# A change to a kernel

A Trainium2 kernel in Tile for eight cores. Each change is traced through the code before it is run; then its result is given, and at the end why.

## The inputs

From the reference program:

~~~python
kernel_name = 'mk_perceiver_d1_seqx_r4_191c13'
~~~

The reference program's inputs, by name, type and shape, before any split over the cores:

~~~text
x: bfloat16 [128, 32, 1024]
ctx_1024: bfloat16 [128, 257, 256]
mask_SxS2_ff0: bfloat16 [32, 257]
L0_attn_Lambda_ri: bfloat16 [64, 2]
L0_attn_p_ri: bfloat16 [64, 2]
L0_attn_q_ri: bfloat16 [64, 2]
L0_attn_Vc_ri: bfloat16 [64, 64, 2]
L0_attn_Ct_ri: bfloat16 [1, 64, 2]
L0_attn_Bp: bfloat16 [64, 1]
L0_attn_D: bfloat16 [1]
L0_attn_log_step: bfloat16 [1]
L0_ffn_A_w: bfloat16 [512, 1024]
L0_ffn_B_w: bfloat16 [1024, 512]
L0_ffn_Wq_w: bfloat16 [16, 1024]
L0_ffn_keys: bfloat16 [64, 16]
~~~

## The kernel

This version passes the check below. Parts that the changes do not touch are left out, as marked.

~~~python
import numpy as np
import ml_dtypes
import concourse.bass as bass
import concourse.tile as tile
from concourse import mybir
from concourse.kernels.custom_comms.operand import DstId, get_peer_info, remote_transfer
from concourse.libnrt import PhysicalAddress
A = mybir.AluOpType
F = mybir.ActivationFunctionType
AX = mybir.AxisListType
f32 = mybir.dt.float32
bf16 = mybir.dt.bfloat16
PSUM = bass.MemoryType.PSUM
NB = 16
NT = 4
EPS = 1e-5
def input_shard_spec():
    c = ("core_a", "core_b", "hbm")
    return {"x": (c, None, None), "ctx_1024": (c, None, None)}
def _consts():
    p = np.arange(128)
    ident = np.eye(128)
# ... lines 23 to 25 left out
    for bi in range(4):
# ... lines 27 to 50 left out
def kernel(tc, ins, outs):
    nc = tc.nc
    V, S, T, G = nc.vector, nc.scalar, nc.tensor, nc.gpsimd
# ... lines 54 to 57 left out
    cf_d = nc.inline_tensor(cf_np, name="const_f")
    from contextlib import ExitStack
    with ExitStack() as es:
        sb1 = es.enter_context(tc.tile_pool(name="sb1", bufs=1))
        sb2 = es.enter_context(tc.tile_pool(name="sb2", bufs=2))
        sb3 = es.enter_context(tc.tile_pool(name="sb3", bufs=3))
        psc = es.enter_context(tc.tile_pool(name="psc", bufs=2, space=PSUM))
        pmm = es.enter_context(tc.tile_pool(name="pmm", bufs=1, space=PSUM))
        pff = es.enter_context(tc.tile_pool(name="pff", bufs=1, space=PSUM))
        p1 = es.enter_context(tc.tile_pool(name="p1", bufs=1, space=PSUM))
        dr = es.enter_context(tc.tile_pool(name="dr", bufs=1, space=bass.MemoryType.DRAM))
        every = sb1.tile([128, 7, NT, 1024], bf16, name="every")
        xf = x[:, :, :].flatten_outer_dims()
        xt = [sb1.tile([128, 1024], bf16, name=f"x{t}") for t in range(NT)]
        cn = []
        def load_ctx(t, parts, extra=None):
            c = sb1.tile([128, 4, 2, 256], bf16, name=f"ctx{t}", tag="cx", bufs=3)
            cn.append(c)
            n = 4 // parts
            for i in range(parts):
                nc.sync.dma_start(
                    out=c[:, i * n:(i + 1) * n].rearrange("p b c f -> p b (c f)"),
                    in_=ctx[t * 4 + i * n:t * 4 + (i + 1) * n, 0:256, :].rearrange("b (p c) f -> p b (c f)", c=2))
                if extra is not None and i == 0:
                    nc.sync.dma_start(out=extra[:], in_=mask[:, :].unsqueeze(0).broadcast_to([4, 32, 257]))
        prm_b = sb1.tile([64, 6], bf16, name="prm_b")
        lam_b = sb1.tile([64, 2], bf16, name="lam_b")
        vc_b = sb1.tile([64, 64, 2], bf16, name="vc_b")
        bp_b = sb1.tile([64, 64], bf16, name="bp_b")
        ls_b = sb1.tile([64, 1], bf16, name="ls_b")
        d_b = sb1.tile([1, 1], bf16, name="d_b")
        cb = sb1.tile([128, 768], bf16, name="cb")
        cf = sb1.tile([128, 1672], f32, name="cf")
        warm = sb1.tile([1, 1], f32, name="warm")
        V.memset(warm[:], 0.0)
        v256 = sb1.tile([32, NT, 33], bf16, name="v256")
        V.memset(v256[:], 1.0)
        ctl = sb1.tile([NB, 256], bf16, name="ctl")
        nc.scalar.dma_start(out=xt[0][:, 512:1024], in_=xf[0:128, 512:1024])
        S.activation(warm[:], warm[:], F.Exp)
        nhalf = sb1.tile([128, 1], f32, name="nhalf")
        V.memset(nhalf[:], -0.5)
        mrep = sb1.tile([128, 257], bf16, name="mrep")
# ... lines 101 to 112 left out
        def load_v256(eng, t):
            eng.dma_start(
                out=v256[:, t, 0:32],
                in_=ctx[t * 4:t * 4 + 4, 256, :].rearrange("b (g d) -> b g d", d=32))
        load_v256(nc.gpsimd, 0)
        ident = cb[:, 0:128]
# ... lines 119 to 121 left out
        a_n = sb1.tile([128, 4, 1024], bf16, name="a_n")
        b_n = sb1.tile([128, 8, 512], bf16, name="b_n")
        wq = sb1.tile([16, 1024], bf16, name="wq")
        ky = sb1.tile([64, 16], bf16, name="ky")
# ... lines 126 to 138 left out
        v33 = [sb1.tile([128, 4, 2, 8, 33], bf16, name=f"v33_{t}") for t in range(2)]
        for t in range(2):
            V.memset(v33[t][:, :, :, :, 32:33], 1.0)
        ones = sb1.tile([128, 1], bf16, name="ones")
        V.memset(ones[:], 1.0)
        mz = sb1.tile([128, 32], bf16, name="mz")
        V.memset(mz[:], 0.0)
        mrows = [sb1.tile([128, 128], bf16, name=f"mrow{i}") for i in range(2)]
        for m in mrows:
            V.memset(m[:], 0.0)
        crow = sb1.tile([128, 1024], bf16, name="crow")
        V.memset(crow[:], 0.0)
        k256 = sb1.tile([128, 2, NB], bf16, name="k256")
        def tail_keys():
            V.tensor_copy(mz[0:32, :], mrep[0:32, 256:257].broadcast_to([32, 32]))
            ptl = p1.tile([128, 2, NB], bf16, name="ptl", tag="tr")
            for h in range(2):
                T.transpose(ptl[:, h], ctl[:, h * 128:(h + 1) * 128], ident[0:NB, 0:NB])
            V.tensor_copy(k256[:], ptl[:])
        kd = sb1.tile([128, NT, 4, 2, 32], bf16, name="kd")
        vd = sb1.tile([32, 2, 4, 8, 33], bf16, name="vd")
        def tails_k(t):
            for h in range(2):
                (V if t == 0 else G).tensor_tensor(
                    kd[:, t, :, h, :], indk[:, :, h, :],
                    k256[:, h, t * 4:t * 4 + 4].unsqueeze(2).broadcast_to([128, 4, 32]), A.mult)
        def tails_v(t):
            G.tensor_tensor(
                vd[:, t % 2].rearrange("p b g e -> p (b g) e"),
                ident[0:32, 0:32].unsqueeze(2).broadcast_to([32, 32, 33]),
                v256[:, t, :].unsqueeze(1).broadcast_to([32, 32, 33]), A.mult)
        def rstd_of(mv, name, scale=1.0):
            ve = sb3.tile([128, 2], f32, name=name, tag="rstd")
            if scale == 1.0:
                V.tensor_scalar(ve[:, 0:1], mv[:, 1:2], EPS, None, A.add)
            else:
                V.tensor_scalar(ve[:, 0:1], mv[:, 1:2], EPS, scale, A.add, A.mult)
            G.tensor_tensor(ve[:, 1:2], ve[:, 0:1], nhalf[:], A.pow)
            return ve[:, 1:2]
        def stats(src, name):
            st = sb3.tile([128, 2, 6], f32, name=name + "s", tag="bst")
            for i in range(2):
                V.bn_stats(st[:, i], src[:, i * 512:(i + 1) * 512])
            mv = sb3.tile([128, 2], f32, name=name + "m", tag="bmv")
            V.bn_aggr(mv[:], st[:])
            return mv
        rcs = sb1.tile([128, 16, 8], f32, name="rcs")
        xp, qT, et, kT, ex, an, x1T = {}, {}, {}, {}, {}, {}, {}
        qs = {}
        def q_stats(t):
            mv = stats(xt[t], f"q{t}")
            rs = rstd_of(mv, f"qr{t}", 32.0)
            xp[t] = sb2.tile([128, 2, 4, 4, 32], bf16, name="xp", bufs=3)
            for h in range(2):
                (V if t == 0 else G).tensor_copy(xp[t][:, h], xt[t][:, h * 512:(h + 1) * 512].rearrange("p (g r d) -> p r g d", g=4, r=4))
            qs[t] = (mv, rs)
        def q_norm(t):
            mv, rs = qs[t]
            qn = sb2.tile([128, 1024], bf16, name="qn", bufs=1)
            V.tensor_scalar(qn[:], xp[t][:].rearrange("p h r g d -> p (h r g d)"), mv[:, 0:1], rs, A.subtract, A.mult)
            qs[t] = qn
        def q_trans(t):
            pq = p1.tile([128, 2, 4, 128], bf16, name="pq", tag="tr")
            qv = qs[t][:].rearrange("p (h r k) -> p h r k", h=2, r=4)
            for h in range(2):
                for r in range(4):
                    T.transpose(pq[:, h, r], qv[:, h, r], ident)
            qT[t] = sb2.tile([128, 2, 4, 128], bf16, name="qT")
            V.tensor_copy(qT[t][:], pq[:])
        def q_tail(t, safe=False):
            pe = p1.tile([32, 128], f32, name="pe", tag="tr")
# ... lines 210 to 218 left out
            et[t] = sb2.tile([32, 128], bf16, name="et")
            S.activation(et[t][:], pe[:], F.Exp)
        def keys(i):
            t, bi = divmod(i, 4)
            pk = p1.tile([128, 2, 256], bf16, name="pk", tag="tr")
            for h in range(2):
                for c in range(2):
                    T.transpose(pk[:, h, c * 128:(c + 1) * 128], cn[t][:, bi, c, h * 128:(h + 1) * 128], ident)
            kT[i] = sb2.tile([128, 2, 256], bf16, name="kT", bufs=3)
            V.tensor_copy(kT[i][:], pk[:])
        def vals(i):
            t, bi = divmod(i, 4)
            G.tensor_copy(v33[t % 2][:, bi, :, :, 0:32], cn[t][:, bi].rearrange("p c (g d) -> p c g d", d=32))
        pss = {}
        def scores(i, safe=False):
            t, bi = divmod(i, 4)
            ps = [psc.tile([128, 2, 2, 2, 128], f32, name="ps") for _ in range(2)]
# ... lines 236 to 256 left out
        def expo(i, gp):
            e = sb3.tile([128, 2, 2, 2, 128], bf16, name="e", bufs=4)
            S.activation(e[:], pss[i][gp][:], F.Exp)
            ex[i, gp] = e
        nmT = {}
        place = select = None
        def max_setup():
            nonlocal place, select
            place = sb1.tile([8, 56], bf16, name="place")
            V.memset(place[:], 0.0)
            V.tensor_copy(place[:, 24:32], ident[0:8, 0:8])
            select = sb1.tile([128, 8, 128], bf16, name="select", tag="s4a")
            V.tensor_copy(select[:], ident[:, 0:8].unsqueeze(2).broadcast_to([128, 8, 128]))
        def maxes(i):
            t, bi = divmod(i, 4)
            qb = sb1.tile([128, 2, 4, 32], bf16, name="qb", tag="s4b")
            V.tensor_copy(qb[:], qT[t][:, :, :, bi * 32:bi * 32 + 32])
            m8 = sb1.tile([128, 8], f32, name="m8", tag="s4c")
            for h in range(2):
                for g in range(4):
                    lo = 32 * g
                    pm = p1.tile([128, 257], f32, name="pmax", tag="pv")
# ... lines 279 to 289 left out
            mb = sb1.tile([128, 8], bf16, name="m8b", tag="s4d")
            V.tensor_scalar(mb[:], m8[:], -1.0, None, A.mult)
            pt = p1.tile([8, 128], bf16, name="pmt", tag="tr")
            T.transpose(pt[:], mb[:], ident)
            nmT[i] = sb1.tile([128, 128], bf16, name=f"nmT{bi}", tag=f"nmT{bi}")
# ... lines 295 to 297 left out
        def values(i, gp):
            t, bi = divmod(i, 4)
            if gp == 0:
                pv = pvs[i] = p1.tile([128, 8, 33], f32, name="pv", tag="pv")
# ... lines 302 to 314 left out
            an[i] = sb1.tile([128, 8, 32], bf16, name=f"an{bi}", tag=f"an{bi}", bufs=2)
            V.tensor_tensor(an[i][:], pv[:, :, 0:32], rc.unsqueeze(2).broadcast_to([128, 8, 32]), A.mult)
        toep = sb1.tile([128, 1024], bf16, name="toep")
        def s4_gen():
# ... lines 319 to 323 left out
            eye2 = sb1.tile([64, 128], f32, name="eye2")
            G.tensor_copy(eye2[:].rearrange("p (c j) -> p c j", c=2),
                          ident[0:64, 0:64].unsqueeze(1).broadcast_to([64, 2, 64]))
            w = sb1.tile([64, 128], f32, name="s4w")
            G.tensor_tensor(w[:].rearrange("p (c j) -> p c j", c=2),
                            vc_b[:].rearrange("p j c -> p c j"),
                            bp_b[:].unsqueeze(1).broadcast_to([64, 2, 64]), A.mult)
            X = sb1.tile([64, 2, 2], f32, name="s4X")
            Y = sb1.tile([64, 2, 2], f32, name="s4Y")
# ... lines 333 to 335 left out
            prm = sb1.tile([64, 20], f32, name="prm")
            t1 = sb1.tile([64, 2, 2, 2], f32, name="s4t1")
            t2 = sb1.tile([64, 2, 2, 2], f32, name="s4t2")
# ... lines 339 to 349 left out
            ex = sb1.tile([64, 1], f32, name="s4ex")
# ... lines 351 to 353 left out
            kpad = dr.tile([1, 1536], bf16, name="kpad")
            nc.sync.dma_start(out=kpad[:, 0:512], in_=crow[1:2, 0:512])
            pp = pmm.tile([128, 19], f32, name="pp", tag="mm")
            T.matmul(pp[:], lhsT=eye2[:], rhs=prm[:, 0:19], start=True, stop=True)
            pm = sb1.tile([128, 19], f32, name="pm")
            V.tensor_copy(pm[:], pp[:])
            a = sb1.tile([128, 512], f32, name="s4a")
            b = sb1.tile([128, 512], f32, name="s4b")
            c = sb1.tile([128, 512], f32, name="s4c")
            d = sb1.tile([128, 512], f32, name="s4d")
# ... lines 364 to 371 left out
            ts = sb1.tile([128, 8, 8], f32, name="s4ts")
            pt = [pmm.tile([128, 4, 8], f32, name="pt0", tag="mm"), pff.tile([128, 4, 8], f32, name="pt1", tag="ff")]
            def recip(q):
                cols = slice(q * 128, (q + 1) * 128)
                V.reciprocal(c[:, cols], d[:, cols])
                G.tensor_tensor(a[:, cols], a[:, cols], c[:, cols], A.mult)
                G.tensor_tensor(b[:, cols], b[:, cols], c[:, cols], A.mult)
            def fold(q):
                for ab, part in ((a, slice(0, 8)), (b, slice(8, 16))):
                    for h in range(2):
                        lo = 64 * h
                        T.matmul(pt[h][:, q, :], lhsT=ab[lo:lo + 64, q * 128:(q + 1) * 128], rhs=pm[lo:lo + 64, part],
                                 start=(q == 0 and ab is a), stop=(q == 3 and ab is b), skip_group_check=True)
# ... lines 385 to 399 left out
            z = sb1.tile([128, 12, 8], f32, name="s4z")
            ar = sb1.tile([128, 2, 8], f32, name="s4ar")
            def tx(i):
                return ts[:, :, 2 * i:2 * i + 2].rearrange("p o c -> p c o")
            def both(v):
                return v.unsqueeze(1).broadcast_to([128, 2, 8])
            def m(o, p, q, op=A.mult):
                G.tensor_tensor(o, p, q, op)
# ... lines 408 to 423 left out
            pb = sb1.tile([128, 16, 16], f32, name="s4pb")
# ... lines 425 to 427 left out
            bs = sb1.tile([128, 16], f32, name="s4bs")
            V.tensor_reduce(bs[:], pb[:], AX.X, A.add)
            pkk = pmm.tile([128, 8], f32, name="pkk", tag="mm")
            T.matmul(pkk[:], lhsT=dc, rhs=bs[:, 0:8], start=True, stop=False)
            T.matmul(pkk[:], lhsT=ds, rhs=bs[:, 8:16], start=False, stop=True)
            ks = sb1.tile([128, 8], f32, name="ks")
            V.tensor_copy(ks[:], pkk[:])
            V.tensor_tensor(ks[0:1, 0:1], ks[0:1, 0:1], d_b[:], A.add)
            kb = sb1.tile([128, 8], bf16, name="kb")
# ... lines 437 to 439 left out
            hank = sb1.tile([128, 1024], bf16, name="hank", tag="s4d")
# ... lines 441 to 443 left out
            cs = sb1.tile([128, 4, 8], f32, name="cs")
# ... lines 445 to 449 left out
            pc = pmm.tile([128, 1], f32, name="pc", tag="mm")
            T.matmul(pc[:], lhsT=tri, rhs=cs[:, 3, 7:8], start=True, stop=True)
            cr = sb1.tile([128, 1], f32, name="cr")
            V.tensor_copy(cr[:], pc[:])
            crb = sb1.tile([128, 8], bf16, name="crb")
            V.tensor_scalar(crb[:], cs[:, 3], cr[:], None, A.add)
            nc.sync.dma_start(out=crow[0:1, :].rearrange("a (p e) -> a p e", e=8), in_=crb[:])
            for h in range(2):
                ph = (p1 if h else pmm).tile([128, 512], f32, name="ph", tag="tr" if h else "mm")
                T.matmul(ph[:], lhsT=flip, rhs=hank[:, h * 512:(h + 1) * 512], start=True, stop=True)
                (S.copy if h else V.tensor_copy)(toep[:, h * 512:(h + 1) * 512], ph[:])
        def conv(po, lhs, h, last=True, part=None):
            n = 0 if part != 1 else 1
            for hh in range(h + 1) if part is None else (part,):
                for r in range(4):
                    off = 512 * (h - hh) - 32 * r
                    if off >= 0:
                        o, w = po[:, :], toep[:, off:off + 512]
                    else:
                        o, w = po[:, -off:512], toep[:, 0:512 + off]
                    T.matmul(o, lhsT=lhs(hh, r), rhs=w, start=(n == 0), stop=(last and hh == h and r == 3),
                             skip_group_check=True)
                    n += 1
        aT = sb1.tile([128, 8, 512], bf16, name="aT")
        bT = sb1.tile([128, 4, 1024], bf16, name="bT")
        wT = sb1.tile([128, 8, 64], bf16, name="wT")
        def weights_gen():
            ac = a_n
            am = sb1.tile([128, 8], f32, name="am")
            def centre(j):
                S.activation(aT[:, 2 * j:2 * j + 2, :].rearrange("p a b -> p (a b)"), a_n[:, j], F.Copy, scale=-1.0 / 1024, accum_out=am[:, j:j + 1])
            def b_part(j):
                pw = pff.tile([128, 8, 128], bf16, name="pw2", tag="ff")
                for i in range(8):
                    T.transpose(pw[:, i], b_n[:, i, j * 128:(j + 1) * 128], ident)
                V.tensor_scalar(bT[:, j, :], pw[:].rearrange("p j n -> p (j n)"), 2.0, None, A.mult)
            def shift(j):
                V.tensor_scalar(ac[:, j], a_n[:, j], am[:, j:j + 1], None, A.add)
            def a_part(m2, copy):
                pw = pff.tile([128, 2, 4, 128], bf16, name="pw", tag="ff")
                for i in range(2):
                    for j in range(4):
                        T.transpose(pw[:, i, j], ac[:, j, (m2 * 2 + i) * 128:(m2 * 2 + i + 1) * 128], ident)
                copy(aT[:, m2 * 2:m2 * 2 + 2, :], pw[:].rearrange("p i j n -> p i (j n)"))
# ... lines 494 to 522 left out
            pk = pff.tile([16, 64], bf16, name="pkey", tag="ff")
            T.transpose(pk[:], ky[:], ident[0:64, 0:64])
            kyT = sb1.tile([16, 64], bf16, name="kyT")
# ... lines 526 to 529 left out
            pw = pff.tile([128, 8, 64], f32, name="pwt", tag="ff")
# ... lines 531 to 540 left out
        x2s, st2s = {}, {}
        def rest1(t):
            x1 = sb2.tile([128, 2, 4, 128], bf16, name="x1T")
            xv = xp[t][:].rearrange("p h r g d -> p h r (g d)")
            for h in range(2):
                px = pmm.tile([128, 4, 128], f32, name="px", tag="mm")
# ... lines 547 to 556 left out
            x1s = sb2.tile([128, 1024], bf16, name="x1s", bufs=2)
            st = sb3.tile([128, 2, 6], f32, name="c_st", tag="bst")
            for h in range(2):
                pi = pmm.tile([128, 512], f32, name="pi", tag="mm")
# ... lines 561 to 568 left out
            mv = sb3.tile([128, 2], f32, name="c_mv", tag="bmv")
            V.bn_aggr(mv[:], st[:])
            mb = sb2.tile([128, 1], bf16, name="mb")
# ... lines 572 to 574 left out
            x2 = x2s[t] = sb2.tile([128, 1024], bf16, name="x2", bufs=2)
            st2 = sb3.tile([128, 2, 6], f32, name="f_st", tag="bst2", bufs=2)
            for h in range(2):
                p = pmm.tile([128, 512], f32, name="po", tag="mm")
# ... lines 579 to 586 left out
                V.scalar_tensor_tensor(x2[:, h * 512:(h + 1) * 512], p[:], rs, x1s[:, h * 512:(h + 1) * 512],
                                       A.mult, A.add)
                V.bn_stats(st2[:, h], x2[:, h * 512:(h + 1) * 512])
                if h == 0:
                    yield
            st2s[t] = st2
        def rest1_last(t):
            x1 = sb2.tile([128, 2, 4, 128], bf16, name="x1T")
            xv = xp[t][:].rearrange("p h r g d -> p h r (g d)")
            px = psc.tile([128, 2, 4, 128], f32, name="pxl", tag="ps")
            for h in range(2):
                for r in range(4):
                    T.matmul(px[:, h, r, :], lhsT=xv[:, h, r], rhs=ident, start=(r == 0), stop=False,
                             skip_group_check=True)
                for bi in range(4):
                    T.matmul(px[:, h, :, bi * 32:bi * 32 + 32],
                             lhsT=an[4 * t + bi][:, h * 4:h * 4 + 4, :],
                             rhs=ident.rearrange("p (r s) -> p r s", r=4), start=False, stop=(bi == 3),
                             skip_group_check=True)
                (V.tensor_copy if h else S.copy)(x1[:, h], px[:, h])
            yield
            x1s = sb2.tile([128, 1024], bf16, name="x1s", bufs=2)
            st = sb3.tile([128, 2, 6], f32, name="c_st", tag="bst")
            pi = psc.tile([128, 2, 512], f32, name="pil", tag="ps")
            for h in range(2):
                pv_ = pi[:, h].rearrange("p (g r d) -> p r g d", g=4, r=4)
                for r in range(4):
                    T.matmul(pv_[:, r], lhsT=x1[:, h, r, :], rhs=ident.rearrange("p (g d) -> p g d", g=4),
                             start=(r == 0), stop=(r == 3), skip_group_check=True)
                S.copy(x1s[:, h * 512:(h + 1) * 512], pi[:, h])
                V.bn_stats(st[:, h], x1s[:, h * 512:(h + 1) * 512])
            mv = sb3.tile([128, 2], f32, name="c_mv", tag="bmv")
            V.bn_aggr(mv[:], st[:])
            mb = sb2.tile([128, 1], bf16, name="mb")
            V.tensor_scalar(mb[:], mv[:, 0:1], -1.0, None, A.mult)
            rs = rstd_of(mv, f"cr{t}")
            yield
            po = psc.tile([128, 2, 512], f32, name="pol", tag="ps")
            conv(po[:, 0], lambda hh, r: x1[:, hh, r, :], 0, last=False, part=0)
            yield
            conv(po[:, 1], lambda hh, r: x1[:, hh, r, :], 1, last=False, part=0)
            yield
            conv(po[:, 1], lambda hh, r: x1[:, hh, r, :], 1, last=False, part=1)
            mean_row(t, mb)
            yield
            x2 = x2s[t] = sb2.tile([128, 1024], bf16, name="x2", bufs=2)
            st2 = sb3.tile([128, 2, 6], f32, name="f_st", tag="bst2", bufs=2)
            for h in range(2):
                T.matmul(po[:, h], lhsT=mrows[t % 2][:], rhs=crow[:, h * 512:(h + 1) * 512], start=False, stop=True,
                         skip_group_check=True)
            for h in range(2):
                V.scalar_tensor_tensor(x2[:, h * 512:(h + 1) * 512], po[:, h], rs, x1s[:, h * 512:(h + 1) * 512],
                                       A.mult, A.add)
            st2s[t] = st2
        def rest2_last(t, send, store):
            x2 = x2s[t]
            u2T = sb2.tile([128, 8, 128], bf16, name="u2T", bufs=1)
            pu = psc.tile([128, 2, 8, 128], bf16, name="pul", tag="ps")
            psr = pmm.tile([128, 64], f32, name="psrl", tag="mm")
            pz = pff.tile([128, 512], f32, name="pz", tag="ff")
            for h in range(2):
                for m in range(4 * h, 4 * h + 4):
                    T.transpose(pu[:, h, m % 4], x2[:, m * 128:(m + 1) * 128], ident)
                (V.tensor_copy if h else S.copy)(u2T[:, 4 * h:4 * h + 4], pu[:, h, 0:4])
            for h in range(2):
                V.bn_stats(st2s[t][:, h], x2[:, h * 512:(h + 1) * 512])
            for h in range(2):
                for m in range(4 * h, 4 * h + 4):
                    T.matmul(psr[:], lhsT=u2T[:, m], rhs=wT[:, m], start=(m == 0), stop=(m == 7))
            mv2 = sb3.tile([128, 2], f32, name="f_mv", tag="bmv2", bufs=2)
            V.bn_aggr(mv2[:], st2s[t][:])
            rs2 = rstd_of(mv2, f"fr{t}")
            s0 = sb2.tile([128, 64], f32, name="s0")
            S.copy(s0[:], psr[:])
            r8, gt, scale = gate(s0, rs2)
            for m in range(8):
                T.matmul(pz[:], lhsT=u2T[:, m], rhs=aT[:, m], start=(m == 0), stop=(m == 7))
            pf = psc.tile([128, 2, 512], f32, name="pfl", tag="ps")
            T.matmul(pf[:, 1], lhsT=ident, rhs=x2[:, 512:1024], start=True, stop=False, skip_group_check=True)
            zg = sb2.tile([128, 64, 8], bf16, name="zg")
            zf = zg[:].rearrange("p e k -> p (e k)")
            zT = sb2.tile([128, 4, 128], bf16, name="zT")
            pzv = pz[:].rearrange("p (e k) -> p e k", k=8)
            for q in range(2):
                e = slice(32 * q, 32 * q + 32)
                V.scalar_tensor_tensor(zg[:, e], pzv[:, e], scale,
                                       gt[:, e].unsqueeze(2).broadcast_to([128, 32, 8]), A.mult, A.mult)
            for q in range(2):
                pzt = p1.tile([128, 2, 128], bf16, name="pztl", tag="pv" if q else "tr")
                for n in range(2):
                    T.transpose(pzt[:, n], zf[:, (2 * q + n) * 128:(2 * q + n + 1) * 128], ident)
                (V.tensor_copy if q else S.copy)(zT[:, 2 * q:2 * q + 2], pzt[:])
            o = sb2.tile([128, 1024], bf16, name="o")
            for n in range(2):
                for h in range(2):
                    T.matmul(pf[:, h], lhsT=zT[:, n], rhs=bT[:, n, h * 512:(h + 1) * 512], start=(n == 0 and h == 0),
                             stop=False, skip_group_check=True)
            for h in range(2):
                for n in range(2, 4):
                    T.matmul(pf[:, h], lhsT=zT[:, n], rhs=bT[:, n, h * 512:(h + 1) * 512], start=False,
                             stop=(n == 3), skip_group_check=True)
            V.tensor_tensor(o[:, 0:512], pf[:, 0], x2[:, 0:512], A.add)
            send(t, o, 0, NT - 1)
            S.copy(o[:, 512:1024], pf[:, 1])
            send(t, o, 1, NT)
            store()
        def mean_row(t, mb):
            pm_ = p1.tile([1, 128], f32, name="pmean", tag="tr")
            T.matmul(pm_[:], lhsT=mb[:], rhs=ident, start=True, stop=True)
            V.tensor_copy(mrows[t % 2][0:1, :], pm_[:])
        def gate(s0, rs2):
            r8 = sb2.tile([128, 16], f32, name="r8")
            s1 = sb2.tile([128, 64], f32, name="s1")
            s2 = sb2.tile([128, 64], f32, name="s2")
            nm = sb2.tile([128, 4], f32, name="nm")
            V.max(r8[:, 0:8], s0[:])
            V.scalar_tensor_tensor(nm[:, 0:1], r8[:, 0:1], -1.0, rs2, A.mult, A.mult)
            eg = sb2.tile([128, 64], f32, name="eg")
            S.activation(eg[:], s0[:], F.Exp, bias=nm[:, 0:1], scale=rs2)
            V.match_replace(s1[:], r8[:, 0:8], s0[:], -3e38)
            V.max(r8[:, 8:16], s1[:])
            V.match_replace(s2[:], r8[:, 8:16], s1[:], -3e38)
            gt = sb2.tile([128, 64], f32, name="gt")
            V.scalar_tensor_tensor(gt[:], s2[:], -3e38, eg[:], A.is_le, A.mult, accum_out=nm[:, 1:2])
            V.reciprocal(nm[:, 2:3], nm[:, 1:2])
            V.tensor_tensor(nm[:, 3:4], nm[:, 2:3], rs2, A.mult)
            return r8, gt, nm[:, 3:4]
        def rest2(t, send):
            x2 = x2s[t]
            u2T = sb2.tile([128, 8, 128], bf16, name="u2T", bufs=1)
            pu = pff.tile([128, 8, 128], bf16, name="pu", tag="ff")
            for m in range(8):
                T.transpose(pu[:, m], x2[:, m * 128:(m + 1) * 128], ident)
            S.copy(u2T[:, 0:4], pu[:, 0:4])
            V.tensor_copy(u2T[:, 4:8], pu[:, 4:8])
            mv2 = sb3.tile([128, 2], f32, name="f_mv", tag="bmv2", bufs=2)
            V.bn_aggr(mv2[:], st2s[t][:])
            rs2 = rstd_of(mv2, f"fr{t}")
            yield
            psr = pff.tile([128, 64], f32, name="psr", tag="ff")
            for m in range(8):
                T.matmul(psr[:], lhsT=u2T[:, m], rhs=wT[:, m], start=(m == 0), stop=(m == 7))
            s0 = sb2.tile([128, 64], f32, name="s0")
            V.tensor_copy(s0[:], psr[:])
            yield
            r8, gt, scale = gate(s0, rs2)
            pz = pff.tile([128, 512], f32, name="pz", tag="ff")
            for m in range(4):
                T.matmul(pz[:], lhsT=u2T[:, m], rhs=aT[:, m], start=(m == 0), stop=False)
            yield
            for m in range(4, 8):
                T.matmul(pz[:], lhsT=u2T[:, m], rhs=aT[:, m], start=False, stop=(m == 7))
            zg = sb2.tile([128, 64, 8], bf16, name="zg")
            V.scalar_tensor_tensor(zg[:], pz[:].rearrange("p (e k) -> p e k", k=8), scale,
                                   gt[:].unsqueeze(2).broadcast_to([128, 64, 8]), A.mult, A.mult)
            yield
            zf = zg[:].rearrange("p e k -> p (e k)")
            pzt = pff.tile([128, 4, 128], bf16, name="pzt", tag="ff")
            for n in range(4):
                T.transpose(pzt[:, n], zf[:, n * 128:(n + 1) * 128], ident)
            zT = sb2.tile([128, 4, 128], bf16, name="zT")
            V.tensor_copy(zT[:], pzt[:])
            yield
            o = sb2.tile([128, 1024], bf16, name="o")
            for h in range(2):
                pf = pff.tile([128, 512], f32, name="pf", tag="ff")
                for n in range(4):
                    T.matmul(pf[:], lhsT=zT[:, n], rhs=bT[:, n, h * 512:(h + 1) * 512], start=(n == 0), stop=(n == 3))
                V.tensor_tensor(o[:, h * 512:(h + 1) * 512], pf[:], x2[:, h * 512:(h + 1) * 512], A.add)
                yield
            send(t, o, slice(0, 2), t)
        of = out[:, :, :].flatten_outer_dims().rearrange("(r t p) (h f) -> t p r h f", r=8, p=128, h=2)
        late = []
        total = []
        flags = sb1.tile([128, 8, 1], f32, name="flags")
        redo = nc.dram_tensor("redo", [8, 128, NT * 1024], bf16, kind="Internal")
# ... lines 763 to 766 left out
        with tc.collective(replica_groups=[list(range(8))], shared_outs=[every[:], flags[:], redo[:]], sems=NT + 3) as cc, \
                tc.manual_schedule():
            def send(t, o, h, k):
                cols = slice(0, 1024) if isinstance(h, slice) else slice(h * 512, (h + 1) * 512)
                pat = of[t].rearrange("p r h f -> p r (h f)")[:, :, cols]
                if k == 0:
                    cc.wait_entry_barrier(synchronizes=[every[:]])
                for arm in tc.SwitchCoreId([mybir.EngineType.Pool], n=128):
                    rank = arm.logical % 8
                    base = arm.logical - rank
                    if rank:
                        peer = get_peer_info(arm.pa, phys[base])
                        cc.remote_dma_fused([remote_transfer(
                            dst_ids=[DstId(rid=phys[base].rid, pnc=phys[base].pnc)],
                            dma_engine_mask=peer.peer_dma_mask, remote_sem=cc.sems[k].sem,
                            src=o[:, cols], dst=every[:, rank - 1, t, cols])])
                late.append((k, pat, o[:, cols], every[:, :, t, cols]))
            def store():
                while late:
                    k, pat, own, got = late.pop(0)
                    for arm in tc.SwitchCoreId([mybir.EngineType.Pool, mybir.EngineType.SP], n=128):
                        if arm.logical % 8 == 0:
                            inc = sum(get_peer_info(phys[arm.logical + q], arm.pa).peer_dma_mask.bit_count()
                                      for q in range(1, 8))
                            cc.wait_inc(cc.sems[k], inc, acquire=[got])
                            nc.sync.dma_start(out=pat[:, 0], in_=own)
                            nc.sync.dma_start(out=pat[:, 1:8], in_=got)
            def nxt(it):
                return next(it, None)
            s4 = s4_gen()
# ... lines 797 to 805 left out
            def s4_step(i, p):
                if (i, p) in s4_at:
                    nxt(s4)
            for i in range(17):
# ... lines 810 to 857 left out
                if bi == (1 if t else 0) and t + 1 < NT:
                    q_stats(t + 1)
                if bi == 2 and 0 < t < NT - 1:
                    q_trans(t + 1)
                if bi == 3 and t + 1 < NT:
                    tails_k(t + 1)
                    tails_v(t + 1)
                if bi == 2:
                    store()
            ra = rest1_last(3)
            nxt(ra)
            nxt(r1)
            nxt(ra)
            nxt(r2)
            r2 = rest2(2, send)
            nxt(r2)
            nxt(ra)
            nxt(ra)
            nxt(r2)
            nxt(ra)
            c1 = sb1.tile([128, 128], f32, name="c1", tag="s4a")
            c2 = sb1.tile([128, 128], f32, name="c2", tag="s4b")
            bad = sb1.tile([128, 2], f32, name="bad")
            rf = rcs[:].rearrange("p i g -> p (i g)")
            V.tensor_scalar(c1[:], rf, 1e-15, None, A.is_ge)
            V.scalar_tensor_tensor(c2[:], rf, 1e15, c1[:], A.is_le, A.mult, accum_out=bad[:, 0:1])
            V.tensor_scalar(bad[:, 0:1], bad[:, 0:1], -1.0, 128.0, A.mult, A.add)
            on = sb1.tile([128, 128], f32, name="on", tag="s4c")
            G.memset(on[:], 1.0)
            nxt(r2)
            nxt(ra)
            nxt(r2)
            nxt(r2)
            pb = p1.tile([128, 1], f32, name="pbad", tag="tr")
            T.matmul(pb[:], lhsT=on[:], rhs=bad[:, 0:1], start=True, stop=True)
            V.tensor_copy(bad[:, 1:2], pb[:])
            nxt(r2)
            nxt(r2)
            nxt(r2)
            store()
            inc = cc.remote_dma_broadcast_einops(flags[:], bad[:, 1:2], remote_sem=cc.sems[NT + 1],
                                                 repeat="R p f -> S p R f")
            cc.wait_inc(cc.sems[NT + 1], inc, acquire=[flags[:]])
            rest2_last(3, send, store)
            fm = sb1.tile([128, 1], f32, name="fm")
            V.tensor_reduce(fm[:], flags[:].rearrange("p r f -> p (r f)"), AX.X, A.max)
            fi = sb1.tile([128, 1], mybir.dt.int32, name="fi")
            V.tensor_copy(fi[:], fm[:])
            anybad = nc.values_load(fi[0:1, 0:1], min_val=0, max_val=16384)
            with tc.If(anybad > 0):
                max_setup()
                del cn[:]
                for t in range(NT):
                    load_ctx(t, 1)
                    q_stats(t)
# ... lines 913 to 930 left out
                    def resend(t, o, h, k):
                        return cc.remote_dma_broadcast_einops(
                            redo[:, :, t * 1024:(t + 1) * 1024], o[:], remote_sem=cc.sems[NT + 2],
                            repeat="R p f -> S R p f")
# ... lines 935 to 937 left out
                    total.append(resend(*o_t[0]))
                cc.wait_inc(cc.sems[NT + 2], sum(total), acquire=[redo[:, :, :]])
                for t in range(NT):
                    nc.sync.dma_start(out=of[t].rearrange("p r h f -> p r (h f)"),
                                      in_=redo[:, :, t * 1024:(t + 1) * 1024].rearrange("r p f -> p r f"))
~~~

## The check

Each version is built for the chip and then run in the instruction-level simulator with its race detector on. The run must end, and the outputs must be finite and agree with the reference within bounds. A version can fail by a data race, a semaphore race, a deadlock, NaN or inf, wrong values, a read of memory that it has not written, or a refusal by the build. The simulator fills memory that was never written with NaN and refuses most reads of bytes that still belong to an earlier tile. Tile gives a tile its slot at its first write; tiles of one tag take their slots in the order in which the code first writes them, while other ready work may be reordered; a deadlock over slots is found when the kernel is built.

## Change 1, to the kernel above

~~~diff
--- before.py
+++ after.py
@@ -61,11 +61,13 @@
         sb1 = es.enter_context(tc.tile_pool(name="sb1", bufs=1))
         sb2 = es.enter_context(tc.tile_pool(name="sb2", bufs=2))
         sb3 = es.enter_context(tc.tile_pool(name="sb3", bufs=3))
-        psc = es.enter_context(tc.tile_pool(name="psc", bufs=2, space=PSUM))
         pmm = es.enter_context(tc.tile_pool(name="pmm", bufs=1, space=PSUM))
         pff = es.enter_context(tc.tile_pool(name="pff", bufs=1, space=PSUM))
         p1 = es.enter_context(tc.tile_pool(name="p1", bufs=1, space=PSUM))
         dr = es.enter_context(tc.tile_pool(name="dr", bufs=1, space=bass.MemoryType.DRAM))
+        banks = es.enter_context(ExitStack())
+        psc = banks.enter_context(tc.tile_pool(name="psc", bufs=2, space=PSUM))
+        pq4 = None
         every = sb1.tile([128, 7, NT, 1024], bf16, name="every")
         xf = x[:, :, :].flatten_outer_dims()
         xt = [sb1.tile([128, 1024], bf16, name=f"x{t}") for t in range(NT)]
@@ -321,7 +323,7 @@
             ec = cf[:, 1032:1288].rearrange("p (o i) -> p o i", o=16)
             dc, ds = cf[:, 1288:1416], cf[:, 1416:1544]
             tri = cf[:, 1544:1672]
-            eye2 = sb1.tile([64, 128], f32, name="eye2")
+            eye2 = sb1.tile([64, 128], f32, name="eye2", tag="s4d")
             G.tensor_copy(eye2[:].rearrange("p (c j) -> p c j", c=2),
                           ident[0:64, 0:64].unsqueeze(1).broadcast_to([64, 2, 64]))
             w = sb1.tile([64, 128], f32, name="s4w")
@@ -593,27 +595,28 @@
         def rest1_last(t):
             x1 = sb2.tile([128, 2, 4, 128], bf16, name="x1T")
             xv = xp[t][:].rearrange("p h r g d -> p h r (g d)")
-            px = psc.tile([128, 2, 4, 128], f32, name="pxl", tag="ps")
-            for h in range(2):
+            for h in range(2):
+                px = pq4.tile([128, 4, 128], f32, name="pxl", tag="qb" if h else "qa")
                 for r in range(4):
-                    T.matmul(px[:, h, r, :], lhsT=xv[:, h, r], rhs=ident, start=(r == 0), stop=False,
+                    T.matmul(px[:, r, :], lhsT=xv[:, h, r], rhs=ident, start=(r == 0), stop=False,
                              skip_group_check=True)
                 for bi in range(4):
-                    T.matmul(px[:, h, :, bi * 32:bi * 32 + 32],
+                    T.matmul(px[:, :, bi * 32:bi * 32 + 32],
                              lhsT=an[4 * t + bi][:, h * 4:h * 4 + 4, :],
                              rhs=ident.rearrange("p (r s) -> p r s", r=4), start=False, stop=(bi == 3),
                              skip_group_check=True)
-                (V.tensor_copy if h else S.copy)(x1[:, h], px[:, h])
+                (V.tensor_copy if h else S.copy)(x1[:, h], px[:])
             yield
             x1s = sb2.tile([128, 1024], bf16, name="x1s", bufs=2)
             st = sb3.tile([128, 2, 6], f32, name="c_st", tag="bst")
-            pi = psc.tile([128, 2, 512], f32, name="pil", tag="ps")
-            for h in range(2):
-                pv_ = pi[:, h].rearrange("p (g r d) -> p r g d", g=4, r=4)
+            for h in range(2):
+                pi = pq4.tile([128, 512], f32, name="pil", tag="qd" if h else "qc")
+                pv_ = pi[:].rearrange("p (g r d) -> p r g d", g=4, r=4)
                 for r in range(4):
                     T.matmul(pv_[:, r], lhsT=x1[:, h, r, :], rhs=ident.rearrange("p (g d) -> p g d", g=4),
                              start=(r == 0), stop=(r == 3), skip_group_check=True)
-                S.copy(x1s[:, h * 512:(h + 1) * 512], pi[:, h])
+                S.copy(x1s[:, h * 512:(h + 1) * 512], pi[:])
+            for h in range(2):
                 V.bn_stats(st[:, h], x1s[:, h * 512:(h + 1) * 512])
             mv = sb3.tile([128, 2], f32, name="c_mv", tag="bmv")
             V.bn_aggr(mv[:], st[:])
@@ -621,48 +624,51 @@
             V.tensor_scalar(mb[:], mv[:, 0:1], -1.0, None, A.mult)
             rs = rstd_of(mv, f"cr{t}")
             yield
-            po = psc.tile([128, 2, 512], f32, name="pol", tag="ps")
-            conv(po[:, 0], lambda hh, r: x1[:, hh, r, :], 0, last=False, part=0)
-            yield
-            conv(po[:, 1], lambda hh, r: x1[:, hh, r, :], 1, last=False, part=0)
-            yield
-            conv(po[:, 1], lambda hh, r: x1[:, hh, r, :], 1, last=False, part=1)
-            mean_row(t, mb)
+            po = [pq4.tile([128, 512], f32, name="pol", tag=q) for q in ("qa", "qb")]
+            conv(po[0][:], lambda hh, r: x1[:, hh, r, :], 0, last=False, part=0)
+            yield
+            conv(po[1][:], lambda hh, r: x1[:, hh, r, :], 1, last=False, part=0)
+            yield
+            mean_row(t, mb, S.copy)
+            conv(po[1][:], lambda hh, r: x1[:, hh, r, :], 1, last=False, part=1)
             yield
             x2 = x2s[t] = sb2.tile([128, 1024], bf16, name="x2", bufs=2)
-            st2 = sb3.tile([128, 2, 6], f32, name="f_st", tag="bst2", bufs=2)
-            for h in range(2):
-                T.matmul(po[:, h], lhsT=mrows[t % 2][:], rhs=crow[:, h * 512:(h + 1) * 512], start=False, stop=True,
+            for h in range(2):
+                T.matmul(po[h][:], lhsT=mrows[t % 2][:], rhs=crow[:, h * 512:(h + 1) * 512], start=False, stop=True,
                          skip_group_check=True)
             for h in range(2):
-                V.scalar_tensor_tensor(x2[:, h * 512:(h + 1) * 512], po[:, h], rs, x1s[:, h * 512:(h + 1) * 512],
+                V.scalar_tensor_tensor(x2[:, h * 512:(h + 1) * 512], po[h][:], rs, x1s[:, h * 512:(h + 1) * 512],
                                        A.mult, A.add)
-            st2s[t] = st2
-        def rest2_last(t, send, store):
+        def rest2_end(t, send, bank):
             x2 = x2s[t]
-            u2T = sb2.tile([128, 8, 128], bf16, name="u2T", bufs=1)
-            pu = psc.tile([128, 2, 8, 128], bf16, name="pul", tag="ps")
-            psr = pmm.tile([128, 64], f32, name="psrl", tag="mm")
-            pz = pff.tile([128, 512], f32, name="pz", tag="ff")
-            for h in range(2):
-                for m in range(4 * h, 4 * h + 4):
-                    T.transpose(pu[:, h, m % 4], x2[:, m * 128:(m + 1) * 128], ident)
-                (V.tensor_copy if h else S.copy)(u2T[:, 4 * h:4 * h + 4], pu[:, h, 0:4])
-            for h in range(2):
-                V.bn_stats(st2s[t][:, h], x2[:, h * 512:(h + 1) * 512])
-            for h in range(2):
-                for m in range(4 * h, 4 * h + 4):
-                    T.matmul(psr[:], lhsT=u2T[:, m], rhs=wT[:, m], start=(m == 0), stop=(m == 7))
-            mv2 = sb3.tile([128, 2], f32, name="f_mv", tag="bmv2", bufs=2)
-            V.bn_aggr(mv2[:], st2s[t][:])
-            rs2 = rstd_of(mv2, f"fr{t}")
+            half = [slice(0, 512), slice(512, 1024)]
+            u2T = sb2.tile([128, 8, 128], bf16, name="u2T", bufs=2)
+            for h in range(2):
+                pu = bank["pu"][h]([128, 4, 128], bf16, name="pul")
+                for m in range(4):
+                    T.transpose(pu[:, m], x2[:, (4 * h + m) * 128:(4 * h + m + 1) * 128], ident)
+                S.copy(u2T[:, 4 * h:4 * h + 4], pu[:])
+            yield
+            psr = bank["psr"]([128, 64], f32, name="psrl")
+            for m in range(8):
+                T.matmul(psr[:], lhsT=u2T[:, m], rhs=wT[:, m], start=(m == 0), stop=(m == 7))
             s0 = sb2.tile([128, 64], f32, name="s0")
             S.copy(s0[:], psr[:])
+            st2 = st2s.get(t)
+            if st2 is None:
+                st2 = sb3.tile([128, 2, 6], f32, name="f_st", tag="bst2", bufs=2)
+                for h in range(2):
+                    V.bn_stats(st2[:, h], x2[:, half[h]])
+            mv2 = sb3.tile([128, 2], f32, name="f_mv", tag="bmv2", bufs=2)
+            V.bn_aggr(mv2[:], st2[:])
+            rs2 = rstd_of(mv2, f"fr{t}")
+            yield
             r8, gt, scale = gate(s0, rs2)
+            yield
+            pz = bank["pz"]([128, 512], f32, name="pzl")
             for m in range(8):
                 T.matmul(pz[:], lhsT=u2T[:, m], rhs=aT[:, m], start=(m == 0), stop=(m == 7))
-            pf = psc.tile([128, 2, 512], f32, name="pfl", tag="ps")
-            T.matmul(pf[:, 1], lhsT=ident, rhs=x2[:, 512:1024], start=True, stop=False, skip_group_check=True)
+            yield
             zg = sb2.tile([128, 64, 8], bf16, name="zg")
             zf = zg[:].rearrange("p e k -> p (e k)")
             zT = sb2.tile([128, 4, 128], bf16, name="zT")
@@ -671,29 +677,36 @@
                 e = slice(32 * q, 32 * q + 32)
                 V.scalar_tensor_tensor(zg[:, e], pzv[:, e], scale,
                                        gt[:, e].unsqueeze(2).broadcast_to([128, 32, 8]), A.mult, A.mult)
+            yield
+            pf = [bank["pf"][h]([128, 512], f32, name="pfl") for h in range(2)]
+            own = [h for h in range(2) if h or t < NT - 1]
+            for h in own:
+                T.matmul(pf[h][:], lhsT=ident, rhs=x2[:, half[h]], start=True, stop=False, skip_group_check=True)
             for q in range(2):
-                pzt = p1.tile([128, 2, 128], bf16, name="pztl", tag="pv" if q else "tr")
+                pzt = bank["pzt"][q]([128, 2, 128], bf16, name="pztl")
                 for n in range(2):
                     T.transpose(pzt[:, n], zf[:, (2 * q + n) * 128:(2 * q + n + 1) * 128], ident)
                 (V.tensor_copy if q else S.copy)(zT[:, 2 * q:2 * q + 2], pzt[:])
+            yield
             o = sb2.tile([128, 1024], bf16, name="o")
-            for n in range(2):
+            for q in range(2):
                 for h in range(2):
-                    T.matmul(pf[:, h], lhsT=zT[:, n], rhs=bT[:, n, h * 512:(h + 1) * 512], start=(n == 0 and h == 0),
-                             stop=False, skip_group_check=True)
-            for h in range(2):
-                for n in range(2, 4):
-                    T.matmul(pf[:, h], lhsT=zT[:, n], rhs=bT[:, n, h * 512:(h + 1) * 512], start=False,
-                             stop=(n == 3), skip_group_check=True)
-            V.tensor_tensor(o[:, 0:512], pf[:, 0], x2[:, 0:512], A.add)
-            send(t, o, 0, NT - 1)
-            S.copy(o[:, 512:1024], pf[:, 1])
-            send(t, o, 1, NT)
-            store()
-        def mean_row(t, mb):
+                    for n in range(2 * q, 2 * q + 2):
+                        T.matmul(pf[h][:], lhsT=zT[:, n], rhs=bT[:, n, half[h]], start=(n == 0 and h not in own),
+                                 stop=(n == 3), skip_group_check=True)
+            for h in range(2):
+                if h in own:
+                    S.copy(o[:, half[h]], pf[h][:])
+                else:
+                    V.tensor_tensor(o[:, half[h]], pf[h][:], x2[:, half[h]], A.add)
+                if t == NT - 1:
+                    send(t, o, h, NT - 1 + h)
+            if t < NT - 1:
+                send(t, o, slice(0, 2), t)
+        def mean_row(t, mb, copy=V.tensor_copy):
             pm_ = p1.tile([1, 128], f32, name="pmean", tag="tr")
             T.matmul(pm_[:], lhsT=mb[:], rhs=ident, start=True, stop=True)
-            V.tensor_copy(mrows[t % 2][0:1, :], pm_[:])
+            copy(mrows[t % 2][0:1, :], pm_[:])
         def gate(s0, rs2):
             r8 = sb2.tile([128, 16], f32, name="r8")
             s1 = sb2.tile([128, 64], f32, name="s1")
@@ -713,7 +726,7 @@
             return r8, gt, nm[:, 3:4]
         def rest2(t, send):
             x2 = x2s[t]
-            u2T = sb2.tile([128, 8, 128], bf16, name="u2T", bufs=1)
+            u2T = sb2.tile([128, 8, 128], bf16, name="u2T", bufs=2)
             pu = pff.tile([128, 8, 128], bf16, name="pu", tag="ff")
             for m in range(8):
                 T.transpose(pu[:, m], x2[:, m * 128:(m + 1) * 128], ident)
@@ -864,17 +877,31 @@
                     tails_v(t + 1)
                 if bi == 2:
                     store()
+            banks.close()
+            pq4 = banks.enter_context(tc.tile_pool(name="pq4", bufs=1, space=PSUM))
+            def bank(pool, tag):
+                return lambda shape, dtype, name: pool.tile(shape, dtype, name=name, tag=tag)
+            mm, ff, tr, pvb = bank(pmm, "mm"), bank(pff, "ff"), bank(p1, "tr"), bank(p1, "pv")
+            qa, qb, qc, qd = (bank(pq4, q) for q in ("qa", "qb", "qc", "qd"))
             ra = rest1_last(3)
             nxt(ra)
             nxt(r1)
             nxt(ra)
             nxt(r2)
-            r2 = rest2(2, send)
-            nxt(r2)
-            nxt(ra)
+            r2 = rest2_end(2, send, dict(pu=(ff, mm), psr=tr, pz=ff, pzt=(tr, tr), pf=(pvb, mm)))
+            rl = rest2_end(3, send, dict(pu=(qc, qd), psr=tr, pz=qa, pzt=(qc, qd), pf=(qb, ff)))
             nxt(ra)
             nxt(r2)
             nxt(ra)
+            nxt(r2)
+            nxt(ra)
+            nxt(r2)
+            nxt(ra)
+            nxt(r2)
+            nxt(rl)
+            nxt(r2)
+            nxt(r2)
+            nxt(rl)
             c1 = sb1.tile([128, 128], f32, name="c1", tag="s4a")
             c2 = sb1.tile([128, 128], f32, name="c2", tag="s4b")
             bad = sb1.tile([128, 2], f32, name="bad")
@@ -885,25 +912,25 @@
             on = sb1.tile([128, 128], f32, name="on", tag="s4c")
             G.memset(on[:], 1.0)
             nxt(r2)
-            nxt(ra)
-            nxt(r2)
-            nxt(r2)
+            nxt(rl)
+            nxt(rl)
             pb = p1.tile([128, 1], f32, name="pbad", tag="tr")
             T.matmul(pb[:], lhsT=on[:], rhs=bad[:, 0:1], start=True, stop=True)
             V.tensor_copy(bad[:, 1:2], pb[:])
-            nxt(r2)
-            nxt(r2)
-            nxt(r2)
-            store()
+            nxt(rl)
+            nxt(rl)
+            nxt(rl)
             inc = cc.remote_dma_broadcast_einops(flags[:], bad[:, 1:2], remote_sem=cc.sems[NT + 1],
                                                  repeat="R p f -> S p R f")
             cc.wait_inc(cc.sems[NT + 1], inc, acquire=[flags[:]])
-            rest2_last(3, send, store)
+            store()
             fm = sb1.tile([128, 1], f32, name="fm")
             V.tensor_reduce(fm[:], flags[:].rearrange("p r f -> p (r f)"), AX.X, A.max)
             fi = sb1.tile([128, 1], mybir.dt.int32, name="fi")
             V.tensor_copy(fi[:], fm[:])
             anybad = nc.values_load(fi[0:1, 0:1], min_val=0, max_val=16384)
+            banks.close()
+            psc = banks.enter_context(tc.tile_pool(name="psc2", bufs=2, space=PSUM))
             with tc.If(anybad > 0):
                 max_setup()
                 del cn[:]
~~~

### Trace

1. The diff, hunk by hunk.
 - Pools: `psc` is opened last, inside a new ExitStack `banks`; `pq4 = None`.
 - `eye2` joins tag "s4d".
 - `rest1_last`: `px`, `pi`, `po` become one-bank tiles on tags qa to qd; `mean_row` precedes the last conv and copies with `S.copy`; `bn_stats` of x2 leaves.
 - `rest2_last` becomes a generator `rest2_end(t, send, bank)`, used for t=2 and t=3, with banks handed in; `u2T` gets bufs=2; the inner `store()` goes.
 - `mean_row` takes a `copy` argument.
 - `rest2`: `u2T` bufs=2.
 - Tail: `banks.close()`, pool `pq4`, a new interleaving of `ra`, `r2`, `rl`; the `store()` after the last `nxt(r2)` is removed, and one `store()` stands after the flags wait.
 - `psc2` is opened before the `If`.

2. PSUM banks. A `ps` tile is [128,2,2,2,128] f32, 4096 bytes, 2 banks; two of them take 4. `pmm` 1, `pff` 1, `p1` tags "tr" and "pv" 2: total 8. `pq4` holds qa, qb, qc, qd at 2048 bytes each, 4 banks, opened after `psc` is closed. `psc2` again takes 4 after `pq4` is closed. The sum stays 8, and the closed pool is the last opened each time. `scores` reads the name `psc` from the enclosing function, so it finds `psc2`; the `None` in `pq4` is replaced before `nxt(ra)` first runs.

3. `eye2` on "s4d", 512 bytes in a slot of 2048. Does anything need it after `d` is written? Its printed reader is `T.matmul(pp[:], lhsT=eye2[:], ...)`, before `d = sb1.tile(...)`. Lines 364 to 371 are left out; the printed lines show no later read. SBUF growth is one more `u2T`, 2048 bytes, less 512; the total cannot be formed.

4. `rest1_last` accumulation. For each half `px` starts at r=0, clearing its own bank; r=1 to 3 and the four `an` matmuls follow with start=False, and the output columns are as before. The Trainium skill's PSUM page gives a first matmul power over the whole 2 KiB bank and only that bank, so separate qa and qb cannot clear each other. `conv(po[0][:], ..., 0, part=0)` starts at r=0 with off=0 over all 512 columns; part=1 begins with n=1, so it never restarts. The mean row adds with stop=True. `S.copy` into `mrows[1][0:1]` from PSUM is legal for ScalarE, and the matmul reading it comes one segment later.

5. Generator counts. `rest1_last` has 5 yields, hence 6 segments; new `nxt(ra)` calls: 2 before `r2` is replaced, then 4. `rest2_end` has 6 yields, 7 segments: u2T, psr, gate, pz, zg, pf/pzt, output. `nxt(r2)` after creation: 1, 2, 3, 4, then 5, 6 around `nxt(rl)`, then 7 after `G.memset(on[:])`. `nxt(rl)`: 1, 2, then 3, 4, then 5, 6, 7. Both end exactly. `rl` segment 1 reads x2 of t=3, written in the sixth `nxt(ra)`, which comes first.

6. Bank turnover by tag, in code order.
 - qa: px0, po[0] (last read in ra 6), pz of t=3 (rl 4, read rl 5).
 - qb: px1, po[1], pf[0] of t=3 (rl 7).
 - qc and qd: pi, pu (rl 1), pzt (rl 6).
 - ff: pu[0] of t=2 (r2 1), pz (r2 4, read r2 5), pf[1] of t=3 (rl 6, 7).
 - mm: last tile of rest1(2), pu[1] (r2 1), pf[1] (r2 6, 7).
 - tr: psr (r2 2), mean row (ra 5), two pzt (r2 6), psr of t=3 (rl 2), `pb`.
 - pv: pf[0] of t=2.
 Every earlier tile is last read before its successor's first write.

7. Values in `rest2_end`. For t=2, `own` is [0, 1]: the identity matmul starts each bank with x2, and `S.copy` takes the sum out. For t=3, `own` is [1]: bank 0 starts at n=0 and x2 is added by `V.tensor_tensor`. `st2s.get(3)` is None on the first pass, so stats are computed; for t=2 rest1 has set them.

8. SBUF tiles of two slots. x2 of t=2 and t=3 fill two slots, with t=1 finished. `u2T` of t=3 is written in rl 1, after r2 4 read the other. `nm`, `gt`, `s0`, `zg`, `zT` have at most two live.

9. `o`: `o = sb2.tile([128, 1024], bf16, name="o")`, two slots. Who holds an `o` and until when? `send` appends `o[:, cols]` to `late`, and only `store()` reads it, in `nc.sync.dma_start(out=pat[:, 0], in_=own)`. So an `o` lives from its first write to the store that pops it.

10. Which stores pop which tiles? The loop stores at `bi == 2`. After the loop `nxt(r2)` is called once on the generator that precedes `rest2(2, send)`, which is rest2(1). The old `rest2` has 7 yields and `send` comes only in its eighth segment; the old tail's `nxt(r2)` calls on rest2(2) number 1+1+1+2+3 = 8, matching. By that pattern the lone `nxt(r2)` is segment eight of rest2(1), the send of t=1. Lines 810 to 857 are left out, so the count inside the loop is not printed, but otherwise that call would do nothing. On this reading no loop store can pop t=1.

11. Old order: send(1), o(2) written, send(2), `store()` pops t=1 and t=2, then `rest2_last(3)` writes o(3). The removed `store()` was what freed a slot before o(3).

12. New order: send(1) leaves o(1) in `late`; r2 7 writes o(2), in the slot of o(0), and sends it; rl 7 writes o(3) through `V.tensor_tensor(o[:, half[h]], ...)`; only after the flags wait does `store()` read o(1) and o(2). Three live tiles, two slots. o(3)'s first write must wait for o(1)'s release, which needs the store's DMA; that DMA is emitted after o(3)'s write, under `tc.manual_schedule()`, and after sends and flags that follow o(3). Could the store run early? Its queue entries follow, in the code, the instructions that wait for the slot, and nothing printed moves them ahead. The cycle remains.

13. Semaphores: k=0, 1, 2, 3, 4, then NT+1=5 for flags and 6 for redo, each used as before; `sems=NT + 3` is 7. The store waits per k in list order. No mixed increment appears.

14. Weighing: banks, accumulation and generator counts agree. The slots of `o` do not: the store that released o(1) before o(3) was moved behind o(3). The one doubt is the unseen loop portion, which could have stored t=1 already, but the trailing `nxt(r2)` speaks against it. The expected first failure is a slot deadlock, found at build.

Verdict before the run: it deadlocks (chance of passing: 22 in 100).

### Result

The version deadlocked.

~~~text
concourse.bass_interp.DeadlockException: Deadlock detected!
Tile o_2525 (needed by I-2534, InstTensorTensor from kernel.py::701) is waiting for a slot of tag 'o' (without tag= or offset=, a tile's tag is its name) of pool 'sb2' (bufs=2); all of that tag's slots are held by o_2021, o_2359.
If the tiles on a line above must be live at the same time, raise bufs= for their tag or give some of them another tag.
Core 0, ins I-2535, BassTileSwitchBlock from kernel.py::787 deadlocked waiting for instruction I-2534, InstTensorTensor from kernel.py::701 to complete in instruction I-2535
Core 0, ins I-2649, BassTileSwitchBlock from kernel.py::787 deadlocked waiting for instruction I-2648, InstTensorCopy from kernel.py::699 to complete in instruction I-2649
Core 0, ins I-2649, BassTileSwitchBlock from kernel.py::787 deadlocked waiting for instruction I-2635, InstRemoteDMAHostgenTriggerAnt from kernel.py::792 to start in instruction I-2649
Core 0, ins I-2649, BassTileSwitchBlock from kernel.py::787 deadlocked waiting for instruction I-2610, InstRemoteDMAHostgenTriggerAnt from kernel.py::792 to start in instruction I-2649
Core 0, ins I-2649, BassTileSwitchBlock from kernel.py::787 deadlocked waiting for instruction I-2535, BassTileSwitchBlock from kernel.py::787 to start in instruction I-2649
~~~

## Trying a fix

Step 12 already found it: o_2525 is the t=3 tile, whose `V.tensor_tensor`, I-2534, finds both `o` slots held by o_2021 (t=1) and o_2359 (t=2). A `store()` must stand between the t=2 send and the last `nxt(rl)`; this also avoids a third slot.

~~~diff
--- before.py
+++ after.py
@@ -918,4 +918,5 @@
             T.matmul(pb[:], lhsT=on[:], rhs=bad[:, 0:1], start=True, stop=True)
             V.tensor_copy(bad[:, 1:2], pb[:])
+            store()
             nxt(rl)
             nxt(rl)
~~~

The added store pops t=1 and t=2 after their sends and before segment 7 of rl writes o(3). Its DMAs need only earlier sends, so no cycle between cores is added. The later store keeps the two halves of t=3. SBUF use is unchanged from the failing version. The risk is a second fault behind the deadlock, in the reused PSUM banks or in left-out lines; the printed lifetimes show none. Chance of passing: 84 in 100.

The patched version passed the check.

The run confirms the cure: with the earlier stores written before the t=3 `o`, two slots suffice and the check passes; the patched version was not run on a chip. It gives up the change's single late store. "must stand between" is too strong: a store popping t=1 before the t=2 `o` also frees a slot. That the held ids are t=1 and t=2 is likely, not printed.

## Why change 1 failed

A pool slot is free only after the last use of its tile. For `o` on core 0 that use is the `own` read in `store()`, deferred through `late`, and here, under `tc.manual_schedule()`, a store that the code puts behind the t=3 sends can free nothing for the t=3 write that those sends wait for. Before the change, the `store()` ahead of `rest2_last(3, send, store)` kept these lines within `bufs=2`.

On a chip. The build stops while the instructions are being ordered, so no program exists and nothing reaches a chip.

The trace in hindsight. The forecast was right, and by the real cause. Steps 9 to 12 decided it. The message settles the doubt of steps 10 and 14 about left-out loop lines as far as it matters: two earlier o tiles do still hold the slots. That they are those of t=1 and t=2 is likely, since the message gives only ids. The pass of the patched version agrees with the finding of steps 2, 4 and 5 that banks, accumulation and generator counts are sound. Step 5 is false in putting calls 5 and 6 of `nxt(r2)` around an `nxt(rl)`: both stand between the first and the second `nxt(rl)`, and its totals hold. Step 1 is false in saying that `bn_stats` of x2 leaves `rest1_last`: that function never had it. What leaves it is the `st2` tile with `st2s[t] = st2`, and the `bn_stats` of x2 stood in `rest2_last`. Step 9 is false in saying that only `store()` reads the `o[:, cols]` that `send` appends: `send` itself reads it as `src=o[:, cols]` of the remote DMA. On core 0, whose arm sends nothing, the store is the last reader, so none of these slips touches the verdict.

To carry over. When a change moves or removes a deferred store that holds the last read of a pooled tile, and a fixed order such as `tc.manual_schedule()` keeps that store behind work that waits for a later tile of the tag, count the tiles of that tag that are written before the store and that nothing earlier has released; if they are more than bufs=, the store comes too late.
